# A change to a kernel

A Trainium2 kernel in raw Bass. Each change is traced through the code before it is run; then its result is given, and at the end why.

## The inputs

From the reference program:

~~~python
kernel_name = 'mk_cond_resid_d4_seqx_r4_9261a8'
~~~

The reference program's inputs, by name, type and shape:

~~~text
x: float32 [8, 256, 256]
cond_1024: float32 [8, 256]
L0_cond_W_z: float32 [256, 256]
L0_cond_U_z: float32 [256, 256]
L0_cond_C_z: float32 [256, 256]
L0_cond_b_z: float32 [256]
L0_cond_W_r: float32 [256, 256]
L0_cond_U_r: float32 [256, 256]
L0_cond_C_r: float32 [256, 256]
L0_cond_b_r: float32 [256]
L0_cond_W: float32 [256, 256]
L0_cond_U: float32 [256, 256]
L0_cond_C: float32 [256, 256]
L0_cond_b: float32 [256]
L1_cond_W_f: float32 [256, 256]
L1_cond_b_f: float32 [256]
L1_cond_W_i: float32 [256, 256]
L1_cond_b_i: float32 [256]
L1_cond_W_h: float32 [256, 256]
L1_cond_b_h: float32 [256]
L2_cond_Wk: float32 [256, 768]
L2_cond_Wr: float32 [256, 768]
L3_cond_gate_w: float32 [768, 4]
L3_cond_gate_b: float32 [4]
L3_cond_time_w: float32 [256, 8]
L3_cond_time_b: float32 [8]
L3_cond_ew1: float32 [4, 256, 1024]
L3_cond_eb1: float32 [4, 1024]
L3_cond_ew2: float32 [4, 1024, 256]
L3_cond_eb2: float32 [4, 256]
L3_cond_sw1: float32 [256, 1024]
L3_cond_sb1: float32 [1024]
L3_cond_sw2: float32 [1024, 256]
L3_cond_sb2: float32 [256]
~~~

## The kernel

This version passes the check below. Parts that the changes do not touch are left out, as marked.

~~~python
from contextlib import ExitStack
import concourse.bass as bass
from concourse import mybir
F32 = mybir.dt.float32
F16 = mybir.dt.float16
ACT = mybir.ActivationFunctionType
ALU = mybir.AluOpType
AX_X = mybir.AxisListType.X
P = 128
B, T, D = 8, 256, 256
K = D // P
TOK = B * T
SPLIT_SCALE = 64.0
UNSCALE = 1.0 / SPLIT_SCALE
EPS = 1e-8
E = 4
HID = 1024
FC = HID // P
TS = 16
TC = TS * B
N_TILES = T // TS
LAST_UP = TS - 2
MAX_BLOCKS = -(-(E + 1) * FC // (LAST_UP + 1))
CH = 8
CC = CH * B
PAIR = 2 * CH
LAST_UP = TS - 2
NT = 512
N_LOADS = TOK // NT
L_HEAD = T // 3
L_PROPRIO = T - 2 * L_HEAD
CUTS = [0, *sorted((L_HEAD % TS, 2 * L_HEAD % TS)), TS]
HEAD, WRIST = range(0, L_HEAD // TS), range(-(-L_HEAD // TS), 2 * L_HEAD // TS)
def networks(tile):
    masked = [1 + 2] if tile in HEAD else [1 + 1] if tile in WRIST else []
    return [m for m in range(E + 1) if m not in masked]
STAGE = 1024
N_STAGE = 2
BY_POOL = (1, 4, 7, 10, 13)
ROUTED = 4
IN_LATE = 16 * 9
DOUBLED = K * D
def build(nc, xT, condT, w0, u0, c0, b0, w1, b1, wk, wr, gate_w, time_w, small_b, eb1, eb2,
          ew1, ew2, ident, bsel, lower, mask_tok, out):
    with ExitStack() as ctx:
        def sb(name, shape, dt=F32):
            return ctx.enter_context(nc.sbuf_tensor(name, shape, dt))
        def sem(name):
            return ctx.enter_context(nc.semaphore(name))
        X = sb("X", [P, K, TOK])
        pre = sb("pre", [P, 3 * K * TOK])
        bufG, bufI = (pre[:, i * K * TOK:(i + 1) * K * TOK].rearrange("p (j t) -> p j t", t=T) for i in range(2))
        temps = [2 * K * TOK]
        def temp(n):
            temps[0] += n
            return pre[:, temps[0] - n:temps[0]]
        f_c, i_c, c_c, sum_c, norm_f, norm_i = (temp(K * CC).rearrange("p (k n) -> p k n", k=K) for _ in range(6))
        decay_m, decay_a, decay = (temp(K * B * (CH + 1)).rearrange("p (j t) -> p j t", t=CH + 1) for _ in range(3))
        I = temp(P)
        x1_parts = temp(K * CC).bitcast(F16).rearrange("p (h k n) -> p h k n", h=2, k=K)
        rows_y = pre[:, :].rearrange("p (t c) -> p t c", c=3 * K * B)
        rows_last = sb("rows_last", [P, T, K * B])
        x_parts = sb("x_parts", [P, 2, 2, K, CC], F16)
        x_double = sb("x_double", [P, K, CC])
        stage = sb("stage", [P, N_STAGE, STAGE])
        flat_stage = stage[:, :, :].rearrange("p s n -> p (s n)")
        gate_weights = lambda name: (sb(name + "h", [P, 3, K, D], F16), sb(name + "l", [P, 3, K, D], F16))
        W0h, W0l = gate_weights("W0")
        G = flat_stage[:, 0:2 * MAX_BLOCKS * TC].rearrange("p (c j n) -> p c j n", c=2, n=TC)
        Gh, Gl = (flat_stage[:, a * MAX_BLOCKS * TC:(a + 1) * MAX_BLOCKS * TC].bitcast(F16)
                  .rearrange("p (c j n) -> p c j n", c=2, n=TC) for a in (2, 3))
        x3_parts = flat_stage[:, 4 * MAX_BLOCKS * TC:4 * MAX_BLOCKS * TC + 2 * K * TC].bitcast(F16)\
            .rearrange("p (i h k n) -> p i h k n", i=2, h=2, k=K)
        U0h, U0l = gate_weights("U0")
        W1h, W1l = gate_weights("W1")
        Wkh, Wkl = W0h, W0l
        Wrh, Wrl = gate_weights("Wr")
        E1h, E1l = sb("E1h", [P, E + 1, K * HID], F16), sb("E1l", [P, E + 1, K * HID], F16)
        E2h, E2l = sb("E2h", [P, E + 1, FC * D], F16), sb("E2l", [P, E + 1, FC * D], F16)
        I64 = sb("I64", [P, P], F16)
        cond = sb("cond", [P, K, B])
        v0 = sb("v0", [P, 3 * K, B])
        v0_parts = sb("v0_parts", [P, 2, 3 * K * B], F16)
        b0s = sb("b0s", [P, 3 * K])
        b1s = sb("b1s", [P, 3 * K])
        eb1s = sb("eb1s", [P, (E + 1) * FC])
        h_parts = sb("h_parts", [P, 2, K * B], F16)
        hh_, hl_ = h_parts[:, 0, :], h_parts[:, 1, :]
        rhh, rhl, rh32 = sb("rh_hi", [P, K * B], F16), sb("rh_lo", [P, K * B], F16), sb("rh32", [P, K * B])
        gr, gz = sb("gr", [P, K * B]), sb("gz", [P, K * B])
        gf = sb("gf", [P, 2, K * B, 2])
        fma_m, fma_ab = gf[:, 1], sb("fma_ab", [P, K * B, 2])
        cells = sb("cells", [P, K * B, 2])
        gf_sum, o_sum = sb("gf_sum", [P, 2 * K, B]), sb("o_sum", [P, K, B])
        hs32, hs16 = sb("hs32", [P, 2, K * B, 2]), sb("hs16", [P, K * B, 2], F16)
        h32 = sb("h32", [P, 2, K * B])
        zeros, eps, mark = sb("zeros", [P, T]), sb("eps", [P, 1]), sb("mark", [P, 8])
        tcell = sb("tcell", [P, K * B])
        sgc, silu = sb("sgc", [P, K, B]), sb("silu", [P, K, B])
        gws = sb("gws", [P, 3 * K, E])
        tws = sb("tws", [P, K, 2 * E])
        sbb = sb("sbb", [B, 3 * E])
        part = sb("part", [P, T, 3])
        part9 = sb("part9", [P, 3, 3, K * B])
        seg = sb("seg", [P, 3, K * B])
        agg = sb("agg", [P, 3, K * B])
        lg, mod, ex, sc = sb("lg", [B, E]), sb("mod", [B, 2 * E]), sb("ex", [B, E]), sb("sc", [B, E])
        mx, sm, rs = sb("mx", [B, 1]), sb("sm", [B, 1]), sb("rs", [B, 1])
        g3, q3, low = sb("g3", [B, E, E]), sb("q3", [B, E, E]), sb("low", [B, E * E])
        rank, sel5 = sb("rank", [B, E]), sb("sel5", [B, E + 1])
        bs = sb("bs", [B, P])
        mtok, wtok = sb("mtok", [P, N_TILES, E]), sb("wtok", [P, N_TILES, E])
        eb2b = sb("eb2b", [P, E + 1, D])
        bank = [ctx.enter_context(nc.psum_tensor(f"bank{i}", [P, 512], F32)) for i in range(8)]
        in_w0, in_u0, in_small, in_late = sem("in_w0"), sem("in_u0"), sem("in_small"), sem("in_late")
        in_x = [sem(f"in_x{i}") for i in range(N_LOADS)]
        staged = [sem(f"staged{i}") for i in range(N_STAGE)]
        stage_free = sem("stage_free")
        out_done = sem("out_done")
        dve_step, pool_step = sem("dve_step"), sem("pool_step")
        wtok_ready, pool_row, pool_out_ready = sem("wtok_ready"), sem("pool_row"), sem("pool_out_ready")
        w0_hi, u0_hi, w0_ready, u0_ready, x0_ready = (sem(n) for n in ("w0_hi", "u0_hi", "w0_ready", "u0_ready", "x0_ready"))
        v_psum, v_ready = sem("v_psum"), sem("v_ready")
        r_psum, z_psum, hh_psum = sem("r_psum"), sem("z_psum"), sem("hh_psum")
        r_sig, z_sig, hh_tanh = sem("r_sig"), sem("z_sig"), sem("hh_tanh")
        rh_hi_ready, rh_32_ready, rh_lo_ready = sem("rh_hi_ready"), sem("rh_32_ready"), sem("rh_lo_ready")
        h_hi_ready, h_32_ready, h_lo_ready = sem("h_hi_ready"), sem("h_32_ready"), sem("h_lo_ready")
        zh_ready, x1_added = sem("zh_ready"), sem("x1_added")
        last_info, suffix_ready, weighted_ready = sem("last_info"), sem("suffix_ready"), sem("weighted_ready")
        x1_ready, last_psum, last_gates, last_norm, last_decay, sgc_ready, hidden_ready = (sem(n) for n in (
            "x1_ready", "last_psum", "last_gates", "last_norm", "last_decay", "sgc_ready", "hidden_ready"))
        x2_double, x2_hi, x2_parts, x3_hi = sem("x2_double"), sem("x2_hi"), sem("x2_parts"), sem("x3_hi")
        gf_psum, o_psum, gf_tanh, o_tanh, c_tanh = (sem(n) for n in ("gf_psum", "o_psum", "gf_tanh", "o_tanh", "c_tanh"))
        gf_ready, o_ready = sem("gf_ready"), sem("o_ready")
        de_ready, c_ready = sem("de_ready"), sem("c_ready")
        s_hi_ready, s_32_ready, s_lo_ready = sem("s_hi_ready"), sem("s_32_ready"), sem("s_lo_ready")
        x3_added, x3_split = sem("x3_added"), sem("x3_split")
        up_psum, gelu_ready, gh_ready, gl_ready, down_done = (sem(n) for n in (
            "up_psum", "gelu_ready", "gh_ready", "gl_ready", "down_done"))
        part_ready, silu_ready, agg_ready, gate_psum = (sem(n) for n in (
            "part_ready", "silu_ready", "agg_ready", "gate_psum"))
        mx_ready, ex_ready, sel_ready, wsel_psum, w_ready, y_ready, out_ready = (sem(n) for n in (
            "mx_ready", "ex_ready", "sel_ready", "wsel_psum", "w_ready", "y_ready", "out_ready"))
        block = ctx.enter_context(nc.Block())
        flat = lambda t: t.rearrange("p a n -> p (a n)")
        flat4 = lambda t: t[:, :, :, :].rearrange("p g k n -> p (g k n)")
        pieces = []
        for src, hi, lo, n, doubled in ((w1, flat4(W1h), flat4(W1l), 3 * K * D, 0),
                                        (wr, flat4(Wrh), flat4(Wrl), 3 * K * D, DOUBLED),
                                        (ew1, flat(E1h[:, :, :]), flat(E1l[:, :, :]), (E + 1) * K * HID, 0),
                                        (ew2, flat(E2h[:, :, :]), flat(E2l[:, :, :]), (E + 1) * FC * D, 0),
                                        (wk, flat4(Wkh), flat4(Wkl), 3 * K * D, DOUBLED)):
            ends = [0, doubled] if doubled else [0]
            while ends[-1] < n:
                ends.append(min(n, ends[-1] + STAGE))
            for a, z in zip(ends, ends[1:]):
                pieces.append((src[:, a:z], hi[:, a:z], lo[:, a:z], z - a, SPLIT_SCALE * (2 if z <= doubled else 1)))
        first_wk = len(pieces) - 2
        stage_u0 = pre[:, 0:3 * K * D]
        stage_w0 = pre[:, 3 * K * D:2 * 3 * K * D]
        stage_c0 = flat_stage[:, 0:3 * K * D].rearrange("p (g k n) -> p g k n", g=3, k=K)
        @block.sync
        def _(sp):
            sp.dma_start(stage_w0, w0).then_inc(in_w0, 16)
            for i in range(N_LOADS):
                cols = slice(i * NT, (i + 1) * NT)
                sp.dma_start(X[:, :, cols], xT[:, :, cols]).then_inc(in_x[i], 16)
                if i == 0:
                    sp.dma_start(stage_c0, c0).then_inc(in_small, 16)
                    for dst, src in ((cond[:, :, :], condT), (b0s[:, :], b0), (I[:, :], ident)):
                        sp.dma_start(dst, src).then_inc(in_small, 16)
                    sp.dma_start(stage_u0, u0).then_inc(in_u0, 16)
            for dst, src in ((b1s[:, :], b1), (eb1s[:, :], eb1), (eb2b[:, :, :], eb2), (gws[:, :, :], gate_w),
                             (tws[:, :, :], time_w), (sbb[:, :], small_b), (low[:, :], lower), (bs[:, :], bsel),
                             (mtok[:, :, :], mask_tok)):
                sp.dma_start(dst, src).then_inc(in_late, 16)
            sp.wait_ge(v_psum, 1)
            for n, (src, _, _, m, _) in enumerate(pieces):
                if n >= N_STAGE:
                    sp.wait_ge(stage_free, n - N_STAGE + 1)
                sp.dma_start(stage[:, n % N_STAGE, 0:m], src).then_inc(staged[n % N_STAGE], 16)
            for r in range(N_TILES):
                if r in BY_POOL:
                    sp.wait_ge(pool_out_ready, BY_POOL.index(r) + 1)
                else:
                    sp.wait_ge(out_ready, r + 1 - sum(i < r for i in BY_POOL))
                sp.dma_start(out[:, r * TS:(r + 1) * TS, :].rearrange("b t d -> t b d"),
                             rows_last[:, r * TS:(r + 1) * TS, :].rearrange("p t c -> p (t c)")).then_inc(out_done, 16)
            sp.wait_ge(out_done, 16 * N_TILES)
        flat3 = lambda t: t.rearrange("p a c -> p (a c)")
        def halves(t):
            return t.rearrange("p (k b) -> p k b", k=K)
        def routed_rows(t0, m):
            if m < E:
                return flat3(rows_y[:, bass.ds(t0, TS), :])[:, (m - 1) * D:m * D]
            return flat3(rows_last[:, bass.ds(t0, TS), :])
        @block.gpsimd
        def _(pool):
            for n, (_, hi, lo, m, scale) in enumerate(pieces):
                src = stage[:, n % N_STAGE, 0:m]
                pool.wait_ge(staged[n % N_STAGE], 16 * (n // N_STAGE + 1))
                nc.gpsimd.tensor_scalar(src, src, scale, 1.0, ALU.mult, ALU.mult).then_inc(pool_step, 1)
                pool.wait_ge(pool_step, 2 * n + 1)
                if n == first_wk:
                    pool.wait_ge(hh_psum, T)
                nc.gpsimd.tensor_copy(hi, src).then_inc(pool_step, 1)
                pool.wait_ge(pool_step, 2 * n + 2)
                nc.gpsimd.tensor_tensor(lo, src, hi, ALU.subtract).then_inc(stage_free, 1)
            def double_parts(t, c):
                hi, lo = x_parts[:, c % 2, 0], x_parts[:, c % 2, 1]
                x = X[:, :, bass.ds(t * B, CC)]
                nc.gpsimd.tensor_tensor(x_double[:, :, :], x, x, ALU.add)\
                    .then_inc(x2_double, CH)
                pool.wait_ge(x2_double, t + CH)
                nc.gpsimd.tensor_copy(hi, x_double[:, :, :]).then_inc(x2_hi, CH)
                pool.wait_ge(x2_hi, t + CH)
                nc.gpsimd.tensor_tensor(lo, x_double[:, :, :], hi, ALU.subtract).then_inc(x2_parts, CH)
                pool.wait_ge(x2_parts, t + CH)
            pool.wait_ge(hidden_ready, 1)
            double_parts(0, 0)
            pool.wait_ge(hidden_ready, 3)
            double_parts(CH, 1)
            pool.wait_ge(o_psum, 1)
            double_parts(2 * CH, 2)
            pool.wait_ge(o_psum, CH)
            double_parts(3 * CH, 3)
            with pool.Fori(4 * CH, T - PAIR + 1, PAIR) as t0:
                for c in range(2):
                    pool.wait_ge(o_psum, t0 + (c - 2) * CH)
                    double_parts(t0 + c * CH, c)
            nc.gpsimd.memset(mark[:, 7:8], 0.0).then_inc(x2_parts, CH)
            pool.wait_ge(wtok_ready, 1)
            count = 0
            for i in BY_POOL:
                row = X[:, :, i * TC:(i + 1) * TC]
                ys = [halves(routed_rows(i * TS, m)) for m in networks(i)[1:]]
                for n, y in enumerate(ys):
                    m = networks(i)[1:][n]
                    nc.gpsimd.tensor_scalar(y, y, wtok[:, i, m - 1:m], 1.0, ALU.mult, ALU.mult).then_inc(pool_row, 1)
                count += len(ys)
                for y in ys:
                    pool.wait_ge(pool_row, count)
# ... lines 243 to 247 left out
        def project(out_, wh, wl, gate, m, parts, start):
            cols = slice(m * P, (m + 1) * P)
            for k in range(K):
                for n, (w, h) in enumerate(((wh, 0), (wl, 0), (wh, 1))):
                    last = nc.tensor.matmul(out_, w[:, gate, k, cols], parts[:, h, k, :].rearrange("p (t b) -> p t b", b=B),
                                            start=start and k == 0 and n == 0, stop=False, skip_group_check=True)
            return last
        chunk_bank = lambda n: bank[n][:, 0:CC * K].rearrange("p (t m b) -> p t m b", t=CH, m=K)
        RZH = [[chunk_bank(2 * g + c) for g in range(3)] for c in range(2)]
        GF, O = ([bank[n][:, 0:CH * gates * K * 2 * B].rearrange("p (t g h b) -> p t g h b", t=CH, h=2, b=B) for n in banks]
# ... lines 258 to 260 left out
        def gate_products(psum, wh, wl, a, gate, part, blocks=range(K)):
            for m in blocks:
                for k in range(K):
                    for w in ((wh, wl) if part == "hi" else (wh,)):
                        last = nc.tensor.matmul(psum[:, m, :], w[:, gate, k, m * P:(m + 1) * P], a[:, k * B:(k + 1) * B],
                                                start=False, stop=False, skip_group_check=True)
            return last
        def blocks_of(s, nets):
            blocks = [(p, m, f) for p, m in enumerate(nets) for f in range(FC)]
            n = LAST_UP + 1
            return blocks[s * len(blocks) // n:(s + 1) * len(blocks) // n] if 0 <= s < n else []
        segments = []
        for i in range(N_TILES - 1):
# ... lines 274 to 277 left out
        def over_tiles(engine, tile):
            for a, z, nets in segments:
                if (z - a) // TS % 2:
                    tile(a, nets, a // TS % 2)
                    a += TS
                if z > a:
                    with engine.Fori(a, z - 2 * TS + 1, 2 * TS) as t0:
                        for i in range(2):
                            tile(t0 + i * TS, nets, (a // TS + i) % 2)
        @block.tensor
        def _(pe):
# ... lines 289 to 295 left out
            def condition0(c, g):
                for h in range(2):
                    v = v0_parts[:, h:h + 1, g * K * B:(g + 1) * K * B]
                    nc.tensor.matmul(bank[2 * g + c % 2][:, 0:CC * K].rearrange("p (t n) -> p t n", t=CH), I64[:, :],
                                     v.broadcast_to([P, CH, K * B]), start=h == 0, stop=False, skip_group_check=True)
            def project0(c, g, m):
                project(RZH[c % 2][g][:, :, m, :], W0h, W0l, g, m, x_parts[:, c % 2], start=False)
            def project1(n):
                g, m = L1_ORDER[n]
                return project(P1[n % 2], W1h, W1l, g, m, x1_parts, start=True)
            def chunk0(t0, c):
                for u in range(CH):
                    t = t0 + u
                    R, Z, H = (RZH[c % 2][g][:, u] for g in range(3))
# ... lines 310 to 350 left out
            def project2(c, n):
                g, m = divmod(n, K)
                banks, at = (GF, n) if g < 2 else (O, m)
                project(banks[c % 2][:, :, at, 0, :], Wkh, Wkl, g, m, x_parts[:, c % 2], start=at == 0)
            def step2(t, s):
                c, u = divmod(s, CH)
                step_gf, step_o = GF[c % 2][:, u], O[c % 2][:, u]
                def low_weights(psum, gate, blocks):
                    for m in blocks:
                        for k in range(K):
                            nc.tensor.matmul(psum[:, (gate % 2) * K + m, 0, :], Wrl[:, gate, k, m * P:(m + 1) * P],
                                             hh_[:, k * B:(k + 1) * B], start=False, stop=False, skip_group_check=True)
                def high_weights(psum, gate):
                    for m in range(K):
                        for k in range(K):
                            last = nc.tensor.matmul(psum[:, (gate % 2) * K + m], Wrh[:, gate, k, m * P:(m + 1) * P],
                                                    h_parts[:, :, k * B:(k + 1) * B], start=False, stop=False,
                                                    skip_group_check=True)
                    return last
# ... lines 370 to 378 left out
                if 1 <= u <= 3 * K:
                    if u == 1:
                        pe.wait_ge(x2_parts, t + (2 * CH - u))
                    project2(c + 1, u - 1)
            pe.wait_ge(stage_free, len(pieces))
            pe.wait_ge(x2_parts, CH)
            for n in range(3 * K):
                project2(0, n)
            def up(s, j, m, f, x):
                out_ = bank[s % 2][:, j * TC:(j + 1) * TC]
                for k in range(K):
                    cols = slice(k * HID + f * P, k * HID + (f + 1) * P)
                    for n, (w, h) in enumerate(((E1h, 0), (E1l, 0), (E1h, 1))):
                        last = nc.tensor.matmul(out_, w[:, m, cols], x[:, h, k, :],
                                                start=k == 0 and n == 0, stop=k == K - 1 and n == 2)
                return last
            def down(s, j, p, m, f, x):
                acc = bank[5 + p % 2][:, 0:D]
                for n, (part, w) in enumerate(((Gh, E2h), (Gh, E2l), (Gl, E2h))):
                    last = nc.tensor.matmul(acc, part[:, s % 2, j, :], w[:, m, f * D:(f + 1) * D],
                                            start=f == 0 and n == 0, stop=False, skip_group_check=True)
                if m == 0 and f == 0:
                    for k in range(K):
                        for h in range(2):
                            last = nc.tensor.matmul(acc[:, k * P:(k + 1) * P], x[:, h, k, :], I64[:, :],
                                                    start=False, stop=False, skip_group_check=True)
                return last
# ... lines 406 to 420 left out
            def routing_products():
                pe.wait_ge(in_late, IN_LATE)
                pe.wait_ge(silu_ready, 1)
                for k in range(K):
                    nc.tensor.matmul(bank[2][0:B, 0:2 * E], silu[:, k, :], tws[:, k, :], start=k == 0, stop=k == K - 1)
                pe.wait_ge(agg_ready, 1)
                for a in range(3):
                    for k in range(K):
                        last = nc.tensor.matmul(bank[3][0:B, 0:E], agg[:, a, k * B:(k + 1) * B], gws[:, a * K + k, :],
                                                start=a == 0 and k == 0, stop=a == 2 and k == K - 1)
                last.then_inc(gate_psum, 1)
            for s in range(TS):
                step2(s, s)
            def tile(t0, nets, parity):
                for s in range(TS):
                    step2(t0 + s, s)
                    step3(t0 + s, s, nets, x3_parts[:, 1 - parity])
# ... lines 438 to 446 left out
        def _(act):
# ... lines 448 to 454 left out
            def gate1(n):
                g, m = L1_ORDER[n]
                dst = (f_c, i_c, c_c)[g][:, m, :].rearrange("p (t b) -> p t b", b=B)
                return nc.scalar.activation(dst, P1[n % 2], ACT.Sigmoid if g < 2 else ACT.Identity,
                                            bias=b1s[:, g * K + m:g * K + m + 1], scale=UNSCALE)
            def guarded(dst):
                src = norm_f[:, :, :].rearrange("p k (t b) -> p k b t", b=B)
                return nc.scalar.activation(dst.rearrange("p (k b) t -> p k b t", k=K), src, ACT.Identity, bias=eps[:, 0:1])
            def chunk0(t0, c):
                for u in range(CH):
                    t = t0 + u
                    R, Z, H = (RZH[c % 2][g][:, u].rearrange("p m b -> p (m b)") for g in range(3))
# ... lines 467 to 500 left out
            def step2(t):
                act.wait_ge(gf_ready, t + 1)
                nc.scalar.activation(gf[:, :, :, 1], gf_sum[:, :, :].rearrange("p (g m) b -> p g (m b)", g=2), ACT.Tanh,
                                     scale=UNSCALE / 4).then_inc(gf_tanh, 1)
                act.wait_ge(o_ready, t + 1)
                nc.scalar.activation(gz[:, :], flat(o_sum[:, :, :]), ACT.Tanh, scale=UNSCALE / 4).then_inc(o_tanh, 1)
                act.wait_ge(c_ready, t + 2)
                nc.scalar.activation(tcell[:, :], cells[:, :, 1], ACT.Tanh, scale=0.5).then_inc(c_tanh, 1)
            def step3(t, s, nets):
                blocks = blocks_of(s, nets)
                if blocks:
                    act.wait_ge(up_psum, t + 1)
                    act.wait_ge(gl_ready, t - 1)
                    for j, (_, m, f) in enumerate(blocks):
                        last = nc.scalar.activation(G[:, s % 2, j, :], bank[s % 2][:, j * TC:(j + 1) * TC],
                                                    ACT.Gelu_apprx_tanh, bias=eb1s[:, m * FC + f:m * FC + f + 1],
                                                    scale=UNSCALE)
                    last.then_inc(gelu_ready, 2 if s == LAST_UP else 1)
            for s in range(TS):
                step2(s)
            def tile(t0, nets, _):
                for s in range(TS):
                    step2(t0 + s)
                    step3(t0 + s, s, nets)
# ... lines 525 to 532 left out
        def _(dve):
            steps = [0]
            def then_wait(ins):
                steps[0] += 1
                ins.then_inc(dve_step, 1)
                dve.wait_ge(dve_step, steps[0])
# ... lines 539 to 552 left out
            def x0_hi(t, c):
                return nc.vector.tensor_copy(x_parts[:, c % 2, 0], X[:, :, bass.ds(t * B, CC)])
            def x0_lo(t, c):
                return nc.vector.tensor_tensor(x_parts[:, c % 2, 1], X[:, :, bass.ds(t * B, CC)], x_parts[:, c % 2, 0],
                                               ALU.subtract)
# ... lines 558 to 575 left out
            def fma(out_):
                return nc.vector.tensor_tensor_scan(out_, flat3(fma_m), flat3(fma_ab[:, :, :]), 0.0,
                                                    ALU.mult, ALU.add)
            def x1_hi(t):
                return nc.vector.tensor_tensor(x1_parts[:, 0], X[:, :, bass.ds(t * B, CC)], halves(zeros[:, 0:K * CC]), ALU.add)
            def x1_lo(t):
                return nc.vector.tensor_tensor(x1_parts[:, 1], X[:, :, bass.ds(t * B, CC)], x1_parts[:, 0], ALU.subtract)
            def gate_sum(k):
                return nc.vector.scalar_tensor_tensor(sum_c[:, k, :], f_c[:, k, :], EPS, i_c[:, k, :], ALU.add, ALU.add)
            def gate_inverse(k):
                return nc.vector.reciprocal(sum_c[:, k, :], sum_c[:, k, :])
            def normal_f():
                return nc.vector.tensor_tensor(norm_f, f_c, sum_c, ALU.mult)
            def normal_i():
                return nc.vector.tensor_tensor(norm_i, i_c, sum_c, ALU.mult)
            by_b = lambda ap: ap.rearrange("p k (t b) -> p k b t", b=B)
            def new_info(t):
                return nc.vector.tensor_tensor(bufI[:, :, bass.ds(t, CH)].rearrange("p (k b) t -> p k b t", k=K),
                                               by_b(norm_i), by_b(c_c), ALU.mult)
            def decay_scan():
                return nc.vector.tensor_tensor_scan(flat3(decay), flat3(decay_m), flat3(decay_a), 0.0, ALU.mult, ALU.add)
            def decay_carry():
                return nc.vector.tensor_copy(decay_a[:, :, 0], decay[:, :, CH])
            def add_decay(t):
                x = by_b(X[:, :, bass.ds(t * B, CC)])
                return nc.vector.tensor_tensor(x, x, decay[:, :, 1:].rearrange("p (k b) t -> p k b t", k=K), ALU.add)
            def between(u, place, t0, c):
                x1, gates, tail, ahead = c >= 1, c >= 1, c >= 2, c < T // CH - 2
                if place == 0:
                    if u == 0 and x1:
                        x1_lo(t0 - CH)
# ... lines 607 to 666 left out
            def last_tail(n, t):
                then_wait(normal_i())
                if n == 1:
                    dve.wait_ge(last_gates, 1)
                new_info(t).then_inc(last_info, 1)
                dve.wait_ge(last_decay, n)
                then_wait(decay_scan())
                add_decay(t)
                then_wait(decay_carry())
            normal_f().then_inc(last_norm, 1)
            dve.wait_ge(last_norm, 1)
            x1_lo(T - CH).then_inc(x1_ready, 1)
            last_tail(1, T - 2 * CH)
            dve.wait_ge(last_gates, 1 + 4)
            for k in range(K):
                then_wait(gate_sum(k))
            for k in range(K):
                then_wait(gate_inverse(k))
            normal_f().then_inc(last_norm, 1)
            dve.wait_ge(last_gates, 1 + 3 * K)
            last_tail(2, T - CH)
            rows = lambda k: range(k * B, (k + 1) * B)
            for k in range(K):
                for j in rows(k):
                    ins = nc.vector.tensor_tensor_scan(bufG[:, j, ::-1], bufG[:, j, ::-1], zeros[:, :], 1.0,
                                                       ALU.mult, ALU.add)
                if k == 0:
                    ins.then_inc(suffix_ready, 1)
            ins.then_inc(suffix_ready, 1)
            for k in range(K):
                dve.wait_ge(suffix_ready, k + 1)
                half = slice(k * B, (k + 1) * B)
                nc.vector.tensor_tensor(bufI[:, half, :], bufI[:, half, :], bufG[:, half, :], ALU.mult)\
                    .then_inc(weighted_ready, 1)
            for k in range(K):
                dve.wait_ge(weighted_ready, k + 1)
                for j in rows(k):
                    ins = nc.vector.tensor_tensor_scan(bufI[:, j, :], bufI[:, j, :], zeros[:, :], 0.0, ALU.add, ALU.add)
            then_wait(ins)
            for a, z in ((0, CH), (CH, TS), (TS, T)):
                x = by_b(X[:, :, a * B:z * B])
                ins = nc.vector.tensor_tensor(x, x, bufI[:, :, a:z].rearrange("p (k b) t -> p k b t", k=K), ALU.add)
                ins.then_inc(hidden_ready, 1)
                if a == 0:
                    nc.vector.tensor_scalar(cells[:, :, 1], flat(cond[:, :, :]), 2.0, None, ALU.mult).then_inc(c_ready, 1)
                    nc.vector.tensor_scalar(halves(hh_), cond[:, :, :], 2.0, None, ALU.mult).then_inc(s_hi_ready, 1)
                    dve.wait_ge(s_hi_ready, 1)
                    nc.vector.scalar_tensor_tensor(halves(hl_), cond[:, :, :], 2.0, halves(hh_),
                                                   ALU.mult, ALU.subtract).then_inc(s_lo_ready, 1)
            dve.wait_ge(hidden_ready, 3)
            dve.wait_ge(sgc_ready, 1)
            nc.vector.tensor_tensor(silu[:, :, :], sgc[:, :, :], cond[:, :, :], ALU.mult).then_inc(silu_ready, 1)
            cell, tanh_g = cells[:, :, 1], gf[:, 0, :, 1]
            def x3_high(t0, a, z, parity):
                n = (z - a) * B
                nc.vector.tensor_tensor(x3_parts[:, parity, 0, :, a * B:z * B], X[:, :, bass.ds((t0 + a) * B, n)],
                                        zeros[:, 0:K * n].rearrange("p (k n) -> p k n", k=K), ALU.add)\
                    .then_inc(x3_hi, z - a)
            def x3_low(t0, a, z, parity):
                hi, lo = (x3_parts[:, parity, h, :, a * B:z * B] for h in range(2))
                nc.vector.tensor_tensor(lo, X[:, :, bass.ds((t0 + a) * B, (z - a) * B)], hi, ALU.subtract)\
                    .then_inc(x3_split, z - a)
            nothing = lambda: None
            def step2(t, s, between, t0, parity):
                c, u = divmod(s, CH)
                def shares(gates, psum):
                    return nc.vector.tensor_reduce(gates[:, :, :], psum[c % 2][:, u].rearrange("p g h b -> p g b h"),
                                                   AX_X, ALU.add)
                dve.wait_ge(gf_psum, t + 1)
                shares(gf_sum, GF).then_inc(gf_ready, 1)
                between()
                dve.wait_ge(gf_tanh, t + 1)
                if s == 0:
                    dve.wait_ge(c_ready, t + 1)
                nc.vector.scalar_tensor_tensor(fma_ab[:, :, 0], cell, 0.5, tanh_g, ALU.mult, ALU.subtract)
                nc.vector.scalar_tensor_tensor(fma_ab[:, :, 1], cell, 0.5, tanh_g, ALU.mult, ALU.add)\
                    .then_inc(de_ready, 1)
                dve.wait_ge(o_psum, t + 1)
                shares(o_sum, O).then_inc(o_ready, 1)
                dve.wait_ge(de_ready, t + 1)
                fma(flat3(cells[:, :, :])).then_inc(c_ready, 1)
                if s == CH + 1:
                    x3_high(t0, 0, CH, parity)
                if s == CH + 2:
                    x3_low(t0, 0, CH, parity)
                if s == TS - 1:
                    x3_high(t0, CH, TS - 1, parity)
                dve.wait_ge(c_tanh, t + 1)
                nc.vector.scalar_tensor_tensor(hh_, gz[:, :], 1.0, tcell[:, :], ALU.add, ALU.mult)\
                    .then_inc(s_hi_ready, 1)
                h = h32[:, s % 2, :]
                nc.vector.scalar_tensor_tensor(h, gz[:, :], 1.0, tcell[:, :], ALU.add, ALU.mult)\
                    .then_inc(s_32_ready, 1)
                dve.wait_ge(s_32_ready, t + 1)
                nc.vector.tensor_tensor(hl_, h, hh_, ALU.subtract).then_inc(s_lo_ready, 1)
                xs = X[:, :, bass.ds(t * B, B)]
                nc.vector.scalar_tensor_tensor(xs, halves(h), 0.5, xs, ALU.mult, ALU.add).then_inc(x3_added, 1)
                if s == TS - 1:
                    dve.wait_ge(x3_added, t + 1)
                    x3_high(t0, TS - 1, TS, parity)
                    dve.wait_ge(x3_hi, t + 1)
                    x3_low(t0, CH, TS, parity)
            def split_high(t, s, nets):
                n = len(blocks_of(s, nets))
                if n:
                    dve.wait_ge(gelu_ready, t + 1)
                    dve.wait_ge(down_done, t - 1 if s == 1 else t)
                    nc.vector.tensor_copy(Gh[:, s % 2, 0:n, :], G[:, s % 2, 0:n, :])\
                        .then_inc(gh_ready, 2 if s == LAST_UP else 1)
            def split_low(t, s, nets):
                n = len(blocks_of(s - 1, nets))
                if n:
                    dve.wait_ge(gh_ready, t)
                    nc.vector.tensor_tensor(Gl[:, (s - 1) % 2, 0:n, :], G[:, (s - 1) % 2, 0:n, :],
                                            Gh[:, (s - 1) % 2, 0:n, :], ALU.subtract)\
                        .then_inc(gl_ready, 2 if s - 1 == LAST_UP else 1)
            def finished_rows(t, s, nets, t0):
                for p, m, f in blocks_of(s - 1, nets):
                    if f == FC - 1:
                        dve.wait_ge(down_done, t + 1)
                        src, bias = bank[5 + p % 2][:, 0:D], eb2b[:, m, :]
                        if m == 0:
                            dst, src, bias = X[:, :, bass.ds(t0 * B, TC)], halves(src), halves(bias)
                        else:
                            dst = routed_rows(t0, m)
                        nc.vector.scalar_tensor_tensor(dst, src, UNSCALE, bias, ALU.mult, ALU.add).then_inc(y_ready, 1)
            stretches = list(zip(CUTS, CUTS[1:]))
            def stretch_sums(t0, some=range(len(stretches))):
                x = X[:, :, bass.ds(t0 * B, TC)].rearrange("p k (t b) -> p k b t", b=B)
                sums = flat3(part[:, bass.ds(t0, TS), :])
                for i in some:
                    a, z = stretches[i]
                    nc.vector.tensor_reduce(halves(sums[:, i * K * B:(i + 1) * K * B]), x[:, :, :, a:z], AX_X, ALU.add)\
                        .then_inc(part_ready, 1)
            for s in range(TS):
                step2(s, s, nothing, 0, 0)
            dve.wait_ge(in_late, IN_LATE)
            def tile(t0, nets, parity):
                for s in range(TS):
                    t = t0 + s
                    step2(t, s, lambda: split_low(t, s, nets), t0, parity)
                    split_high(t, s, nets)
                    if s < len(stretches):
                        stretch_sums(t0 - TS, (s,))
                    finished_rows(t, s, nets, t0 - TS)
            over_tiles(dve, tile)
            nets = networks(N_TILES - 1)
            def tail_blocks(s):
                split_high(T + s, s, nets)
                split_low(T + s + 1, s + 1, nets)
                finished_rows(T + s, s, nets, T - TS)
            dve.wait_ge(x3_added, T)
            stretch_sums(T - TS)
            dve.wait_ge(part_ready, 3 * N_TILES)
            sums = part[:, :, :].rearrange("p (i t) c -> p i (t c)", t=TS)
            ends = (0, L_HEAD, 2 * L_HEAD, T)
            for g in range(3):
                for i, (a, z) in enumerate(stretches):
                    tiles = [j for j in range(N_TILES) if ends[g] <= j * TS + a and j * TS + z <= ends[g + 1]]
                    ins = nc.vector.tensor_reduce(part9[:, g, i, :],
                                                  sums[:, tiles[0]:tiles[-1] + 1, i * K * B:(i + 1) * K * B]
                                                  .rearrange("p i c -> p c i"), AX_X, ALU.add)
            then_wait(ins)
            then_wait(nc.vector.tensor_reduce(seg[:, :, :], part9[:, :, :, :].rearrange("p g i c -> p g c i"),
                                              AX_X, ALU.add))
            nc.vector.tensor_tensor(agg[:, 1, :], seg[:, 0, :], seg[:, 2, :], ALU.add)
            then_wait(nc.vector.tensor_tensor(agg[:, 2, :], seg[:, 1, :], seg[:, 2, :], ALU.add))
            then_wait(nc.vector.tensor_tensor(agg[:, 0, :], agg[:, 1, :], seg[:, 1, :], ALU.add))
            nc.vector.tensor_scalar(agg[:, 0, :], agg[:, 0, :], 1.0 / T, None, ALU.mult)
            nc.vector.tensor_scalar(agg[:, 1:3, :], agg[:, 1:3, :], 1.0 / (L_HEAD + L_PROPRIO), None, ALU.mult)\
                .then_inc(agg_ready, 1)
            tail_blocks(0)
            dve.wait_ge(gate_psum, 1)
            then_wait(nc.vector.tensor_tensor(mod[:, :], bank[2][0:B, 0:2 * E], sbb[:, E:3 * E], ALU.add))
            then_wait(nc.vector.tensor_tensor(lg[:, :], bank[3][0:B, 0:E], sbb[:, 0:E], ALU.add))
            then_wait(nc.vector.scalar_tensor_tensor(lg[:, :], mod[:, 0:E], 1.0, lg[:, :], ALU.add, ALU.mult))
            then_wait(nc.vector.tensor_tensor(lg[:, :], lg[:, :], mod[:, E:2 * E], ALU.add))
            then_wait(nc.vector.reduce_max(mx[:, :], lg[:, :], AX_X))
            nc.vector.tensor_scalar(mx[:, :], mx[:, :], -1.0, None, ALU.mult).then_inc(mx_ready, 1)
            tail_blocks(1)
            dve.wait_ge(ex_ready, 1)
            then_wait(nc.vector.reduce_sum(sm[:, :], ex[:, :], AX_X))
            then_wait(nc.vector.reciprocal(rs[:, :], sm[:, :]))
            then_wait(nc.vector.tensor_scalar(sc[:, :], ex[:, :], rs[:, 0:1], None, ALU.mult))
            scj = sc[:, None, :].broadcast_to([B, E, E])
            sce = sc[:, :, None].broadcast_to([B, E, E])
            then_wait(nc.vector.tensor_tensor(g3[:, :, :], scj, sce, ALU.is_gt))
            then_wait(nc.vector.tensor_tensor(q3[:, :, :], scj, sce, ALU.is_equal))
            then_wait(nc.vector.tensor_tensor(q3[:, :, :], q3[:, :, :], low[:, :].rearrange("p (e j) -> p e j", e=E), ALU.mult))
            then_wait(nc.vector.tensor_tensor(g3[:, :, :], g3[:, :, :], q3[:, :, :], ALU.add))
            then_wait(nc.vector.reduce_sum(rank[:, :], g3[:, :, :], AX_X))
            then_wait(nc.vector.scalar_tensor_tensor(sel5[:, 0:E], rank[:, :], 1.5, sc[:, :], ALU.is_lt, ALU.mult))
            then_wait(nc.vector.reduce_sum(sm[:, :], sel5[:, 0:E], AX_X))
            then_wait(nc.vector.tensor_scalar(sm[:, :], sm[:, :], EPS, None, ALU.add))
            then_wait(nc.vector.reciprocal(rs[:, :], sm[:, :]))
            then_wait(nc.vector.tensor_scalar(sel5[:, 0:E], sel5[:, 0:E], rs[:, 0:1], None, ALU.mult))
            nc.vector.memset(sel5[:, E:E + 1], 1.0).then_inc(sel_ready, 1)
            def add_routed(tiles):
                written = {}
                for place in range(E):
                    for i in tiles:
                        nets = networks(i)[1:]
                        if place < len(nets):
                            m = nets[place]
                            row, y = X[:, :, i * TC:(i + 1) * TC], halves(routed_rows(i * TS, m))
                            if place:
                                dve.wait_ge(dve_step, written[i])
                            ins = nc.vector.scalar_tensor_tensor(row if m < E else y, y, wtok[:, i, m - 1:m], row,
                                                                 ALU.mult, ALU.add)
                            if m < E:
                                steps[0] += 1
                                ins.then_inc(dve_step, 1)
                                written[i] = steps[0]
                            else:
                                ins.then_inc(out_ready, 1)
            n_rows = [len(networks(i)) for i in range(N_TILES)]
            rows_by_dve = [i for i in range(N_TILES - 1) if i not in BY_POOL]
            for s in range(2, TS):
                tail_blocks(s)
                if s == ROUTED:
                    dve.wait_ge(wsel_psum, 1)
                    nc.vector.tensor_tensor(wtok[:, :, :], bank[4][:, None, 0:E].broadcast_to([P, N_TILES, E]),
                                            mtok[:, :, :], ALU.mult).then_inc(wtok_ready, 1)
                    dve.wait_ge(wtok_ready, 1)
                    dve.wait_ge(y_ready, sum(n_rows[:-1]))
                if s > ROUTED:
                    slots = TS - ROUTED - 1
                    k = s - ROUTED - 1
                    if k % 2:
                        pair = (k // 2, slots // 2)
                        add_routed(rows_by_dve[pair[0] * len(rows_by_dve) // pair[1]:
                                               (pair[0] + 1) * len(rows_by_dve) // pair[1]])
            dve.wait_ge(y_ready, sum(n_rows))
            add_routed([N_TILES - 1])
def kernel(**inputs):
    import numpy as np
    import concourse.bacc as bacc
    from concourse.bass_utils import run_bass_kernel_spmd as run
    g = {n: np.asarray(a) for n, a in inputs.items()}
    def halves_first(w):
        return w.reshape(K, P, -1).transpose(1, 0, 2)
    def columns(*bs):
        return np.concatenate(bs).reshape(-1, P).T
    def gates(*ws):
        return np.stack([halves_first(w) for w in ws], axis=1).reshape(P, -1)
    c = lambda n: g["L0_cond_" + n]
    f = lambda n: g["L1_cond_" + n]
    m = lambda n: g["L3_cond_" + n]
    t = np.arange(T)
    mask = np.ones((E, T), np.float32)
    mask[1, L_HEAD:2 * L_HEAD] = 0.0
    mask[2, :L_HEAD] = 0.0
    by_row = mask.reshape(E, N_TILES, TS, 1).repeat(B, axis=3).reshape(E, N_TILES, P)
    arrays = {
        "xT": g["x"].transpose(2, 1, 0).reshape(K, P, TOK).transpose(1, 0, 2),
        "condT": halves_first(g["cond_1024"].T),
        "w0": gates(c("W_r"), c("W_z"), c("W")),
        "u0": gates(c("U_r"), c("U_z"), c("U")),
        "c0": gates(c("C_r"), c("C_z"), c("C")).reshape(P, 3, K, D),
        "b0": columns(c("b_r"), c("b_z"), c("b")),
        "w1": gates(f("W_f").T, f("W_i").T, f("W_h").T),
        "b1": columns(f("b_f"), f("b_i"), f("b_h")),
        "wk": gates(*(g["L2_cond_Wk"][:, i * D:(i + 1) * D] for i in (2, 0, 1))),
        "wr": gates(*(g["L2_cond_Wr"][:, i * D:(i + 1) * D] for i in (2, 0, 1))),
        "gate_w": m("gate_w").reshape(3 * K, P, E).transpose(1, 0, 2),
        "time_w": halves_first(m("time_w")),
        "small_b": np.broadcast_to(np.concatenate([m("gate_b"), m("time_b")]), (B, 3 * E)),
        "eb1": columns(m("sb1"), m("eb1").ravel()),
        "eb2": np.broadcast_to(np.concatenate([m("sb2")[None], m("eb2")]), (P, E + 1, D)),
        "ew1": np.concatenate([m("sw1")[None], m("ew1")]).reshape(E + 1, K, P, HID).transpose(2, 0, 1, 3).reshape(P, -1),
        "ew2": np.concatenate([m("sw2")[None], m("ew2")]).reshape(E + 1, FC, P, D).transpose(2, 0, 1, 3).reshape(P, -1),
        "ident": np.eye(P, dtype=np.float32),
        "bsel": (np.arange(P)[None] % B == np.arange(B)[:, None]).astype(np.float32),
        "lower": np.broadcast_to(np.tril(np.ones((E, E), np.float32), -1).reshape(1, E * E), (B, E * E)),
        "mask_tok": by_row.transpose(2, 1, 0),
    }
    nc = bacc.Bacc("TRN2", target_bir_lowering=False, num_devices=1)
    arrays = {n: np.ascontiguousarray(a) for n, a in arrays.items()}
    aps = {n: nc.dram_tensor("in_" + n, a.shape, mybir.dt.from_np(a.dtype), kind="ExternalInput").ap()
           for n, a in arrays.items()}
    out = nc.dram_tensor("out_0", (B, T, D), F32, kind="ExternalOutput").ap()
    build(nc, **aps, out=out)
    r = run(nc, [{"in_" + n: a for n, a in arrays.items()}], core_ids=[0])
    return r.results[0]["out_0"]
~~~

## The check

Each version is built for the chip and then run in the instruction-level simulator with its race detector on. The run must end, and the outputs must be finite and agree with the reference within bounds. A version can fail by a data race, a semaphore race, a deadlock, NaN or inf, wrong values, a read of memory that it has not written, or a refusal by the build. The simulator fills memory that was never written with NaN and refuses most reads of bytes that still belong to an earlier tile.

## Change 1, to the kernel above

~~~diff
--- before.py
+++ after.py
@@ -36,7 +36,7 @@
     return [m for m in range(E + 1) if m not in masked]
 STAGE = 1024
 N_STAGE = 2
-BY_POOL = (1, 4, 7, 10, 13)
+BY_POOL = (1, 3, 6, 8, 11, 13)
 ROUTED = 4
 IN_LATE = 16 * 9
 DOUBLED = K * D
@@ -866,10 +866,11 @@
                 for place in range(E):
                     for i in tiles:
                         nets = networks(i)[1:]
-                        if place < len(nets):
-                            m = nets[place]
+                        n = place - (E - len(nets))
+                        if n >= 0:
+                            m = nets[n]
                             row, y = X[:, :, i * TC:(i + 1) * TC], halves(routed_rows(i * TS, m))
-                            if place:
+                            if n:
                                 dve.wait_ge(dve_step, written[i])
                             ins = nc.vector.scalar_tensor_tensor(row if m < E else y, y, wtok[:, i, m - 1:m], row,
                                                                  ALU.mult, ALU.add)
~~~

### Trace

1. The hunks.
 - Hunk 1: `BY_POOL` goes from 5 tiles to (1, 3, 6, 8, 11, 13). It feeds the gpsimd tail loop (`pool_row`, `pool_out_ready`, rows of `X`, `rows_y`, `rows_last`), the `sync` output waits, and `rows_by_dve`.
 - Hunk 2: in `add_routed`, the network index becomes `n = place - (E - len(nets))`, guarded by `n >= 0`. It touches the order of the vector instructions, `written`, `dve_step` and `out_ready`.

2. Networks per tile. `L_HEAD = 85`, so `HEAD = range(0, 5)` and `WRIST = range(6, 10)`. `networks(i)[1:]` is [1, 2, 4] for tiles 0 to 4, [1, 3, 4] for 6 to 9, and [1, 2, 3, 4] for 5 and 10 to 15. Every list ends with 4, so every tile has a final step that writes `rows_last`; on the vector engine that step increments `out_ready`.

3. Does every tile lie with exactly one engine? `rows_by_dve` becomes [0, 2, 4, 5, 7, 9, 10, 12, 14], nine tiles, and tile 15 follows in the closing `add_routed([N_TILES - 1])`. Six on gpsimd, ten on vector: 16 in all, none shared.

4. Do the slots cover nine tiles? `slots = 11`; odd `k` is 1, 3, 5, 7, 9, so `k // 2` is 0 to 4 with divisor 5. The bounds 0, 9//5=1, 18//5=3, 27//5=5, 36//5=7, 9 give [0], [2, 4], [5, 7], [9, 10], [12, 14]. All nine appear once, in ascending order.

5. Does `out_ready` count tiles in the order that `sync` expects? The wait is `out_ready >= r + 1 - sum(i < r for i in BY_POOL)`. For r=0 it is 1; r=2: 2; r=4: 3; r=5: 4; r=7: 8-3=5; r=9: 10-4=6; r=10: 7; r=12: 13-5=8; r=14: 15-6=9; r=15: 10. Those are the ranks of the tiles in the vector list. The group [5, 7] is delicate: tile 5 has four networks and tile 7 has three. Under the former indexing, tile 7 would finish at place 2 and tile 5 at place 3, so count 4 would release tile 5 early. Under hunk 2, tile 7 has n = place-1 and tile 5 has n = place. Both finish at place 3, where `for i in tiles` takes 5 and then 7. The Trainium skill states that the VectorE queue is strict FIFO, so the increments follow that order.

6. The new index by hand. Tile 7: place 0 gives n=-1, skipped; place 1 gives n=0, m=1, no wait; place 2 gives n=1, m=3, with a wait on `written[7]`; place 3 gives n=2, m=4. Tile 5: n=0..3, m=1..4. Can `written[i]` be missing? `if n:` is true only after n=0 of that tile stored it, so no KeyError arises. The wait values are `steps[0]` counts already issued on the same queue, so they are reachable. Each accumulation into `row` thus waits for that tile's previous one, and the final instruction reads a completed `row`.

 Group [0] has nothing at place 0 and then a plain chain of n=0, 1, 2. Group [9, 10] has the short tile first and finishes 9, then 10. Tile 15 has four networks, so its order is the former one.

7. Are the inputs of the newly assigned tiles complete? Vector tiles start only after `dve.wait_ge(y_ready, sum(n_rows[:-1]))`, which covers tiles 0 to 14 and does not depend on `BY_POOL`. gpsimd waits only on `wtok_ready`. The new highest tile there is 13, whose last row is finished during tile 14's steps. The vector queue issues that long before the `wtok` product, with many `then_wait` completions on the same queue between them. Tiles 3, 6, 8 and 11 are earlier still.

8. The gpsimd arithmetic. `count += len(ys)` runs with 3, 3, 3, 3, 4, 4 networks; `tensor_scalar` increments `pool_row` once per `y`, and the wait uses `count`. Networks for 6 and 8 are [1, 3, 4], so m-1 is 0, 2, 3, inside `wtok`'s E=4. Slices of `rows_y` at (m-1)*256 end at 768 = 16*48. The adding lines and the `pool_out_ready` increment are left out (243 to 247). The visible interface is `BY_POOL.index(r) + 1`, reaching 6, one per tile in tuple order.

9. Can the output queue stall? `sync` takes tiles in ascending order, and neither compute queue visibly waits on `out_done`. Each side's tiles are ascending too, so no cycle appears. No operand shape or memory changes, and no buffer grows. The different split between gpsimd and vector touches disjoint token columns.

10. Weighing. No fault is found. The riskiest place is the DMA of tile 5 beside tile 7, closed by `n = place - (E - len(nets))`, which makes both end at place 3 in tile order. The remaining doubt is the unseen gpsimd lines. The forecast is that the version passes.

Verdict before the run: it passes the check (chance of passing: 94 in 100).

### Result

The version passed the check.

## Why change 1 passed

A near version failed with a data race:

~~~text
RaceCondition: Single-core race (core 0)
READ(rows_last) without proper synchronization with prior op WRITE(rows_last) which is DVE instruction #5582, but this READ is only synchronized with DVE instructions through #5581. The current op is SDMA packets on HWDGE queue of SP (qSPDynamicHW) engines 0,1,2,3,4,5,6,7,8,9,10,11,12,13,14,15 (#50 on engine 0).
[cut]
~~~

From that version to this one:

~~~diff
--- before.py
+++ after.py
@@ -867,8 +867,9 @@
                     for i in tiles:
                         nets = networks(i)[1:]
-                        if place < len(nets):
-                            m = nets[place]
+                        n = place - (E - len(nets))
+                        if n >= 0:
+                            m = nets[n]
                             row, y = X[:, :, i * TC:(i + 1) * TC], halves(routed_rows(i * TS, m))
-                            if place:
+                            if n:
                                 dve.wait_ge(dve_step, written[i])
                             ins = nc.vector.scalar_tensor_tensor(row if m < E else y, y, wtok[:, i, m - 1:m], row,
~~~

The riskiest place is the output order of tiles 5 and 7. `sync` sends tile 5 once `out_ready` reaches 6 - 2 = 4. This count does not name a tile, so the vector engine must finish its tiles in ascending order.

With the new `BY_POOL`, `rows_by_dve` is [0, 2, 4, 5, 7, 9, 10, 12, 14], and one `add_routed` call takes [5, 7]. Tile 5 has four routed networks and tile 7 three. `n = place - (E - len(nets))` puts the last network of both at place 3, where `for i in tiles` takes 5 before 7.

The near version used `m = nets[place]`. There tile 7 ended at place 2, and its increment was the fourth, so the DMA of tile 5 could start before tile 5's last write. The message fits: the read of `rows_last` is ordered through DVE #5581 but not #5582. Likely #5581 is tile 7's last addition and #5582 tile 5's, which come next to each other in that call; the message names no tile.

The earlier kernel kept `m = nets[place]` safely because its pairs were [0, 2], [3, 5], [6, 8], [9, 11] and [12, 14], none with a longer tile before a shorter one. The rule, that a count releases tiles only in finishing order, comes from the code; the message confirms the unordered read.

The trace in hindsight. The forecast was right. Step 5 decided it: it named the pair [5, 7], the early release of tile 5 at count 4 under the former indexing, and the line that prevents it. The near version's race agrees with it.

The waits recount to 1, 2, 3, 4, 5, 6, 7, 8, 9, 10 for tiles 0, 2, 4, 5, 7, 9, 10, 12, 14, 15. The gpsimd network counts are 3, 3, 3, 3, 4, 4.

Step 8 left open the gpsimd additions and the `pool_out_ready` increment, which are not printed; step 7 rests partly on the left-out body of `segments`. The result settles both for the simulator only. A run on a chip is not run.

To carry over. When a change regroups tiles of unequal chain length that release output DMAs through one shared count, list the finishing order inside each group and compare it with the order in which the waits use the count.
